# A change to a kernel

A Trainium2 kernel in raw Bass for eight cores. Each change is traced through the code before it is run; then its result is given, and at the end why.

## The inputs

From the reference program:

~~~python
kernel_name = 'mk_seq_postln_d1_jaxref_1024_7bf56a'
~~~

The reference program's inputs, by name, type and shape, before any split over the cores:

~~~text
L0_attn_h: float32 [8, 4096, 1024]
L0_attn_W_dkv: float32 [1024, 128]
L0_attn_b_dkv: float32 [128]
L0_attn_W_dq: float32 [1024, 128]
L0_attn_b_dq: float32 [128]
L0_attn_W_uk: float32 [128, 768]
L0_attn_b_uk: float32 [768]
L0_attn_W_uv: float32 [128, 1024]
L0_attn_b_uv: float32 [1024]
L0_attn_W_uq: float32 [128, 768]
L0_attn_b_uq: float32 [768]
L0_attn_W_qr: float32 [128, 256]
L0_attn_b_qr: float32 [256]
L0_attn_W_kr: float32 [1024, 256]
L0_attn_b_kr: float32 [256]
L0_attn_W_o: float32 [1024, 1024]
L0_attn_b_o: float32 [1024]
L0_ffn_kernel: float32 [1024, 1024]
L0_ffn_bias: float32 [1024]
L0_ffn_a: float32 [1024, 16]
L0_ffn_b: float32 [16, 1024]
~~~

## The kernel

This version passes the check below. Parts that the changes do not touch are left out, as marked.

~~~python
import numpy as np
import ml_dtypes
import concourse.bass as bass
import concourse.mybir as mybir
from concourse.bass_utils import run_bass_kernel_spmd
from contextlib import ExitStack
F32 = mybir.dt.float32
BF16 = mybir.dt.bfloat16
AF = mybir.ActivationFunctionType
ALU = mybir.AluOpType
AX = mybir.AxisListType
bfdt = ml_dtypes.bfloat16
D = 1024
H = 16
NP = H // 2
RANK = 16
MAGIC = 12582912.0
def _host_layout(inp, S):
# ... lines 19 to 54 left out
    cosT = np.zeros((128, S), f32)
    sinT = np.zeros((128, S), f32)
    for h in range(16):
        for j in range(8):
            r = 16 * j + h
            cosT[r] = cos4[:, j % 4]
            sinT[r] = (-sin4[:, j % 4]) if j < 4 else sin4[:, j % 4]
    bpad = np.zeros((128, 1024), f32)
    bpad[0:16] = np.asarray(inp["L0_ffn_b"], f32)
    return dict(
        Wq_cat=Wq_cat, bq_cat=bq_cat, Wk_cat=Wk_cat, bk_cat=bk_cat,
        Wqr_jm=Wqr_jm, bqr_jm=bqr_jm, Wkr_jm=Wkr_jm, bkr_jm=bkr_jm,
        cosT=cosT.astype(bfdt), sinT=sinT.astype(bfdt), bpad=bpad,
# ... lines 68 to 73 left out
        W_dkv=np.asarray(inp["L0_attn_W_dkv"], f32),
        W_dq=np.asarray(inp["L0_attn_W_dq"], f32),
        W_uv=np.asarray(inp["L0_attn_W_uv"], f32),
        W_o=np.asarray(inp["L0_attn_W_o"], f32),
        W_ffn=np.asarray(inp["L0_ffn_kernel"], f32),
        a_l=np.asarray(inp["L0_ffn_a"], f32),
# ... lines 80 to 86 stand in the diff
    "ld_wo0", "ld_wo1", "ld_wo2", "ld_wo3", "ld_wf0", "ld_wf1", "ld_wf2", "ld_wf3", "ld_wfk",
    "ld_x0", "ld_x1", "st_x0", "st_x1", "st_out0", "st_out1",
    "ld_xe0", "ld_xe1", "ld_xe2", "ld_xe3", "st_end",
    "init", "bias_in", "x1b_done", "bias_e",
    "mm_ckv", "mm_cq", "mm_kr", "mm_kn", "mm_v", "s_done", "pv_done", "mm_misc",
    "mm_oe", "tr_e", "mm_ze", "mm_fe",
    "ev_ckv", "ev_cq", "ev_kr", "ev_kn", "exp_done", "ln_rstd", "x1b_e", "x1t_e", "fin_e", "lnr_e",
    "rope_k", "ev_v", "rope_q", "ev_misc", "den_free", "rec_done", "nrm_done", "ln_dve",
    "wj_free", "wq1", "wqz", "wscl", "add_e", "bn_e", "mv_e", "x1_e", "z_e", "nb_e",
)
def build_program(S):
    NQT = S // 512
    NKC = S // 128
    NSP = S // 512
    NPAIR = NQT * NP
    NG = NPAIR * NKC
    TU = NP * NKC
    LAST = NQT - 1
    nc = bass.Bass("TRN2", target_bir_lowering=False)
    dr = {}
    def din(name, shape, dt=F32):
        dr[name] = nc.dram_tensor(name, list(shape), dt, kind="ExternalInput").ap()
    din("h", (S, D))
# ... lines 110 to 134 left out
    def scratch(name, shape, dt):
        return nc.dram_tensor(name, list(shape), dt, kind="Internal").ap()
    rotk_scr = scratch("rotk_scr", [256, S], BF16)
    rotq_scr = scratch("rotq_scr", [256, 1024], BF16)
    cq_scr = scratch("cq_scr", [128, S], BF16)
# ... lines 140 to 144 left out
    Ksb = sbt("Ksb", [128, NP * S], BF16)
    Vsb = sbt("Vsb", [128, NKC * 1024], BF16)
    Qsb = sbt("Qsb", [128, NP * 512], BF16)
# ... lines 148 to 152 left out
    wq_sb = sbt("wq_sb", [128, 1024], BF16)
    wqr_sb = sbt("wqr_sb", [128, 256], BF16)
    a_sb = sbt("a_sb", [128, 128], BF16)
    bpad_sb = sbt("bpad_sb", [128, 1024], BF16)
    bo_sb = sbt("bo_sb", [128, 1024], BF16)
    bf_sb = sbt("bf_sb", [128, 1024], BF16)
    ident_sb = sbt("ident_sb", [128, 128], BF16)
    ones_sb = sbt("ones_sb", [128, 32], BF16)
    cq_sb = sbt("cq_sb", [128, 512], BF16)
    cos_sb = sbt("cos_sb", [128, 512], BF16)
    sin_sb = sbt("sin_sb", [128, 512], BF16)
    qra = sbt("qra", [128, 512], BF16)
    qrs = sbt("qrs", [128, 512], BF16)
    qrc = sbt("qrc", [128, 512], BF16)
    rec = sbt("rec", [128, 256], F32)
    rbc = sbt("rbc", [128, 512], F32)
    zb_sb = sbt("zb_sb", [128, 128], BF16)
    bdkv_sb = sbt("bdkv_sb", [128, 1], F32)
    bdq_sb = sbt("bdq_sb", [128, 1], F32)
    bqc_sb = sbt("bqc_sb", [128, NP], F32)
    bkc_sb = sbt("bkc_sb", [128, NP], F32)
    bqr_sb = sbt("bqr_sb", [128, 2], F32)
    bkr_sb = sbt("bkr_sb", [128, 2], F32)
# ... lines 176 to 187 left out
    def bank(b):
        return PS[:, 512 * b:512 * (b + 1)]
# ... lines 190 to 203 left out
    hTb = (osb[:, 0:4096], osb[:, 4096:8192], wbuf[:, 0:4096], wbuf[:, 4096:8192])
    Xb = X.ap().bitcast(BF16)
    wdkv_sb, wdq_sb, wkr_sb = Xb[:, 0:1024], Xb[:, 1024:2048], Xb[:, 2048:4096]
    wk_sb, wuv_sb, buv_sb = Psb[:, 0:1024], Psb[:, 1024:2048], Psb[:, 2048:3072]
# ... lines 208 to 216 stand in the diff
    x1be = [Vsb[:, 1024 * i:1024 * (i + 1)] for i in range(4)]
# ... lines 218 to 223 stand in the diff
    for T in range(NQT):
        qt, nx = T - 1, T + 1
        tail, more = T > 0, nx < NQT
        seq = []
        if tail:
            seq.append((4, ("qp", T, 7)))
# ... lines 230 to 235 left out
        if more:
            for k in range(2):
                seq.append((106, ("qr", nx, k)))
            seq.append((112, ("qp", nx, 0)))
            seq.append((112, ("qp", nx, 1)))
        if tail:
            seq.append((114, ("tr", qt, 3)))
        if more:
            seq.append((112, ("qp", nx, 2)))
# ... lines 245 to 255 left out
        for lo, st in seq:
# ... lines 257 to 285 left out
    misc_no = {}
# ... lines 287 to 290 left out
    for p in range(NP):
        misc_no["qp", 0, p] = n_misc
        n_misc += 1
    for tm, _, st in events:
        g = int(tm) // 256 * TU + int((tm % 256) * TU / 256)
        bg_at.setdefault(min(g, NG - 1), []).append(st)
    for g in sorted(bg_at):
        for st in bg_at[g]:
            if st[0] in ("qr", "qp", "tr", "z") or (st[0], st[-1]) in (("o", 3), ("f", 4)):
                misc_no[st] = n_misc
                n_misc += 1
    def misc_of(st):
        last = {"o": 3, "f": 4}
        return misc_no[st[:4] + (last[st[0]],)] if st[0] in last else misc_no[st]
# ... lines 305 to 307 left out
    for P in range(NPAIR):
        for k, off in enumerate((1, 2, 3, 4, 5, 5, 5 + max(1, NKC // 4 - 1))):
            ep_at.setdefault(min((P + 1) * NKC + off, NG), []).append((P, k))
    with ExitStack() as ctx:
# ... lines 312 to 317 stand in the diff
        ld_wo = [sem["ld_wo%d" % c] for c in range(4)]
        ld_wf = [sem["ld_wf%d" % c] for c in range(4)]
# ... lines 320 to 324 left out
        def _(sp):
            for nm, dst in (("ident", ident_sb), ("bdkv", bdkv_sb), ("bdq", bdq_sb),
                            ("bq_cat", bqc_sb), ("bk_cat", bkc_sb),
# ... lines 328 to 349 stand in the diff
                                 ).then_inc(sem["ld_tabq"], 16)
                if st[0] == "rope":
                    sp.wait_ge(sem["ev_misc"], misc_no["qr", qt, 1] + 1)
                    sp.dma_start(out=rotq_scr[128:256, 512 * par:512 * (par + 1)],
                                 in_=qrc[:, :]).then_inc(sem["st_rqc"], 16)
                    sp.wait_ge(sem["rope_q"], 5 * qt + 5)
                    sp.dma_start(out=rotq_scr[0:128, 512 * par:512 * (par + 1)],
                                 in_=qra[:, :]).then_inc(sem["st_rqa"], 16)
                if st[0] == "qp":
                    p = st[2]
                    sp.wait_ge(sem["st_rqc"], 16 * (qt + 1))
                    sp.wait_ge(sem["st_rqa"], 16 * (qt + 1))
                    sp.wait_ge(sem["ev_misc"], misc_no[st] + 1)
                    for r0, hh in ((48, 2 * p), (112, 2 * p + 1)):
                        src = rotq_scr[:, 512 * par:512 * (par + 1)].rearrange(
                            "(b j s) c -> b j s c", b=2, j=8)[:, :, hh:hh + 1, :].rearrange(
# ... lines 366 to 388 stand in the diff
                    src = rotk_scr[:, tau:tau + 512].rearrange(
                        "(bj p two) c -> bj p two c", p=NP, two=2)[:, :, odd, :]
# ... lines 391 to 399 stand in the diff
                    if P:
                        sp.wait_ge(sem["nrm_done"], P)
                    for hh in range(2):
                        for q in range(2):
                            for r in range(2):
                                sp.dma_start(
                                    out=rbc[64 * hh + 32 * r:64 * hh + 32 * (r + 1),
                                            256 * q:256 * (q + 1)],
                                    in_=rec[64 * hh + 32 * q:64 * hh + 32 * (q + 1), :]
                                ).then_inc(sem["ld_rec"], 16)
            def tail_step(st):
                if st[0] == "xl":
# ... lines 412 to 420 left out
                    if ph == 1:
                        src = dr["h"][512 * qt + 128 * sub:512 * qt + 128 * (sub + 1), :]
                    else:
                        sp.wait_ge(st_x[sub % 2], 16 * (2 * qt + sub // 2 + 1))
                        src = x1_scr[128 * sub:128 * (sub + 1), :]
                    sp.dma_start(out=Xt(n), in_=src).then_inc(ld_x[n % 2], 16)
# ... lines 427 to 436 left out
                if st[0] == "wl":
# ... lines 438 to 442 left out
                    else:
                        sp.wait_ge(sem["mm_kr"], 2 * NSP)
                        sp.wait_ge(sem["mm_cq"], NSP)
# ... lines 446 to 458 left out
            for g in range(NG + 1):
# ... lines 460 to 473 left out
                if g == xe_at:
                    sp.wait_ge(sem["s_done"], xe_at)
                    for i in range(4):
                        sp.dma_start(out=XE[i], in_=dr["h"][512 * LAST + 128 * i:
# ... lines 478 to 485 left out
            sp.wait_ge(st_out[0], 16 * 2 * LAST)
            sp.wait_ge(st_out[1], 16 * 2 * LAST)
# ... lines 488 to 517 stand in the diff
            gp.memset(eps_sb[:, :], 1e-5).then_inc(sem["init"], 1)
            gp.memset(zb_sb[:, :], 0.0).then_inc(sem["init"], 1)
            gp.memset(ones_sb[:, :], 1.0).then_inc(sem["init"], 1)
            for s in range(2, NSP):
                load_h(s)
            gp.dma_start(out=a_sb[:, :].rearrange("p (c n) -> p c n", n=RANK),
                         in_=dr["a_l"].rearrange("(c p) n -> p c n", p=128)
                         ).then_inc(sem["ld_tail"], 16)
            gp.dma_start(out=bpad_sb[:, :], in_=dr["bpad"]).then_inc(sem["ld_tail"], 16)
            gp.wait_ge(sem["ld_krot"], 32 * NSP)
            for half in range(2):
                gp.dma_start(
                    out=wo_p[:, 4096 * half:4096 * (half + 1)].rearrange("p (j k) -> p j k", k=1024),
                    in_=dr["W_o"][512 * half:512 * (half + 1), :].rearrange("(j p) k -> p j k", p=128)
                ).then_inc(sem["st_wo"], 16)
            gp.wait_ge(sem["rope_k"], 5 * NSP)
            gp.dma_start(out=bo_sb[:, :], in_=dr["b_o"].partition_broadcast(128)
                         ).then_inc(sem["ld_tail"], 16)
            gp.dma_start(out=bf_sb[:, :], in_=dr["b_ffn"].partition_broadcast(128)
                         ).then_inc(sem["ld_tail"], 16)
            def tail_step(st):
                if st[0] == "xl":
# ... lines 540 to 544 left out
                    gp.tensor_tensor(Xt(n), Xt(n), (bo_sb if ph == 1 else bf_sb)[:, :], op=ALU.add
                                     ).then_inc(sem["bias_in"], 1)
                if st[0] == "la":
# ... lines 548 to 551 left out
                    gp.tensor_tensor(vare[:, :], mv[:, 1:2], eps_sb[:, 0:1], op=ALU.add
# ... lines 553 to 556 left out
                if st[0] == "ap" and st[2] == 1:
# ... lines 558 to 562 left out
                    elif sub:
                        gp.wait_ge(sem["mm_misc"], misc_no["tr", qt, sub - 1] + 1)
                    else:
                        gp.wait_ge(sem["mm_misc"], misc_no["tr", qt - 1, 3] + 1)
                    gp.tensor_copy(x1b[:, :], Xt(n)).then_inc(sem["x1b_done"], 1)
                if st[0] == "wo":
                    qt, c = st[1:]
                    if qt < 0:
                        gp.wait_ge(sem["st_wo"], 32)
                        gp.wait_ge(sem["mm_cq"], NSP)
                    else:
                        gp.wait_ge(sem["mm_misc"], misc_no["f", qt, 3, 1, 4] + 1)
                    gp.dma_start(out=wbuf[:, 2048 * c:2048 * (c + 1)],
                                 in_=wo_p[:, 2048 * c:2048 * (c + 1)]).then_inc(ld_wo[c], 16)
                if st[0] == "wf":
                    qt, c = st[1:]
                    gp.wait_ge(sem["st_wf"], 128)
                    gp.wait_ge(sem["mm_misc"], misc_no["o", qt, 3, 1, 3] + 1)
# ... lines 581 to 586 left out
            gp.memset(Vsb[:, 4096:4608], 0.0).then_inc(sem["init"], 1)
            for i in range(4):
                gp.wait_ge(ld_xe[i], 16)
                gp.wait_ge(sem["ld_tail"], 64)
                gp.tensor_tensor(XE[i], XE[i], bo_sb[:, :], op=ALU.add).then_inc(sem["bias_e"], 1)
            for i in range(4):
                gp.wait_ge(sem["x1_e"], i + 1)
                gp.tensor_tensor(XE[i], XE[i], bf_sb[:, :], op=ALU.add).then_inc(sem["bias_e"], 1)
        @block.tensor
# ... lines 596 to 669 stand in the diff
                    sub, half, c2 = st[2:]
                    if c2 == 0:
                        pe.wait_ge(sem["ev_misc"], misc_of(st))
                    for c in (2 * c2, 2 * c2 + 1):
                        if sub == 0 and half == 0:
                            pe.wait_ge(sem["nrm_done"], NP * qt + c + 1)
                            if c % 2 == 0:
                                pe.wait_ge(ld_wo[c2], 16 * (qt + 1))
                        m = pe.matmul(bank(7), osb_tok(qt, sub, c),
# ... lines 679 to 682 left out
                if st[0] == "tr":
                    sub = st[2]
                    pe.wait_ge(sem["ev_misc"], misc_no[st])
# ... lines 686 to 690 left out
                if st[0] == "z":
                    sub = st[2]
                    pe.wait_ge(sem["ev_misc"], misc_no[st])
# ... lines 694 to 699 left out
                if st[0] == "f":
                    sub, half, c2 = st[2:]
                    if c2 == 0:
                        pe.wait_ge(sem["ev_misc"], misc_of(st))
                    if sub == 0 and half == 0 and c2 < 4:
                        pe.wait_ge(ld_wf[c2], 16 * (qt + 1))
                    for c in range(2 * c2, min(8, 2 * c2 + 2)):
                        pe.matmul(bank(7), osb_tok(qt, sub, c),
                                  wbuf[:, 1024 * c + 512 * half:1024 * c + 512 * (half + 1)],
                                  start=(c == 0), stop=False)
                    if c2 == 4:
                        pe.matmul(bank(7), zb_sb[:, :], bpad_sb[:, 512 * half:512 * (half + 1)],
                                  start=False, stop=True).then_inc(sem["mm_misc"], 1)
            def scores(g):
                qt, p, kc = g // TU, (g // NKC) % NP, g % NKC
                b0 = 1024 * (g % 2)
                if g == 0:
# ... lines 717 to 725 stand in the diff
                    pe.wait_ge(ld_qr[p], 32 * (qt + 1))
                for hh in range(2):
                    rows = slice(64 * hh, 64 * (hh + 1))
                    k0 = S * p + 128 * kc
                    m = pe.matmul(PS[:, b0 + 512 * hh:b0 + 512 * (hh + 1)],
                                  Ksb[rows, k0:k0 + 128], Qsb[rows, 512 * p:512 * (p + 1)],
                                  tile_position=(64 * hh, 0))
                m.then_inc(sem["s_done"], 1)
            def values(g):
# ... lines 735 to 740 stand in the diff
                    pe.wait_ge(sem["exp_done"], u + 1)
                    p0 = 1024 * (u % 4)
                    for j in range(4):
                        v0 = 1024 * (u % NKC) + 128 * p + 32 * j
                        pe.matmul(PS[32 * j:32 * (j + 1), b0:b0 + 512], Vsb[:, v0:v0 + 32],
# ... lines 746 to 769 left out
            pe.wait_ge(sem["ev_misc"], n_misc)
            for i in range(4):
                for half in range(2):
                    for c in range(8):
                        if i == 0 and half == 0:
                            pe.wait_ge(sem["nrm_done"], NP * LAST + c + 1)
# ... lines 776 to 795 left out
            def ffn(i):
                if i == 0:
                    pe.wait_ge(sem["ld_wfk"], 64)
                for half in range(2):
                    if half:
                        pe.wait_ge(sem["z_e"], i + 1)
                    for c in range(8):
                        pe.matmul(bank(2 * i + half), osb_tok(LAST, i, c),
# ... lines 804 to 807 left out
                    pe.matmul(bank(2 * i + half), zbe[i], bpad_sb[:, 512 * half:512 * (half + 1)],
                              start=False, stop=True).then_inc(sem["mm_fe"], 1)
            for i in range(5):
                if i < 4:
                    turn(i)
                    lora(i)
                if i >= 1:
# ... lines 815 to 852 stand in the diff
            cell = [wjs[:, 32 * i:32 * (i + 1)] for i in range(4)]
            def inv_std(i, ph):
# ... lines 855 to 857 left out
                act.activation(cell[i][:, c0 + 14:c0 + 15], cell[i][:, c0 + 13:c0 + 14], AF.Ln,
                               bias=eps_sb[:, 0:1]).then_inc(sem["lnr_e"], 1)
# ... lines 860 to 862 left out
            for i in range(5):
                if i < 4:
                    inv_std(i, 0)
                    act.wait_ge(sem["nb_e"], i + 1)
                    act.activation(x1be[i], XE[i], AF.Identity, bias=cell[i][:, 14:15],
# ... lines 868 to 874 left out
            for i in range(4):
                inv_std(i, 1)
                act.wait_ge(sem["nb_e"], 4 + i + 1)
                for hf in range(2):
                    act.activation(XE[i][:, 512 * hf:512 * (hf + 1)],
                                   XE[i][:, 512 * hf:512 * (hf + 1)], AF.Identity,
                                   bias=cell[i][:, 30:31], scale=cell[i][:, 31:32]
# ... lines 882 to 893 stand in the diff
                qt = st[1]
                if st[0] == "qr":
                    blk = st[2]
                    dve.wait_ge(sem["mm_misc"], misc_no[st] + 1)
                    if qt:
# ... lines 899 to 940 stand in the diff
                    dve.wait_ge(sem["pv_done"], (P + 1) * NKC)
                    if P:
                        dve.wait_ge(sem["ld_rec"], 128 * P)
                    dve.tensor_copy(rec[:, :], PS[:, 3072:3328]).then_inc(sem["den_free"], 1)
                if 1 <= k <= 4:
# ... lines 946 to 948 left out
                    dve.reciprocal(rec[:, cols], rec[:, cols]).then_inc(sem["rec_done"], 1)
                if k == 6:
                    dve.wait_ge(sem["ld_rec"], 128 * (P + 1))
                    if qt >= 2 and p == 0:
                        dve.wait_ge(sem["mm_misc"], misc_no["f", qt - 2, 3, 1, 4] + 1)
                    dve.tensor_tensor(osb_pair(qt, p), bank(4 + P % 2), rbc[:, :], op=ALU.mult
# ... lines 955 to 961 left out
            def tail_step(st):
                if (st[0], st[-1]) in (("o", 3), ("f", 4)):
# ... lines 964 to 968 left out
                    dve.tensor_tensor(Xh(n, half), bank(7), Xh(n, half), op=ALU.add
                                      ).then_inc(sem["ev_misc"], 1)
                    dve.wait_ge(sem["ev_misc"], m + 1)
# ... lines 972 to 977 left out
                if st[0] == "tr":
                    qt, sub = st[1:]
                    dve.wait_ge(sem["mm_misc"], misc_no[st] + 1)
                    dve.tensor_copy(osb_sub(qt, sub),
                                    PSb[:, 7168:8192].rearrange("p (c t) -> p c t", t=128)
                                    ).then_inc(sem["ev_misc"], 1)
                if st[0] == "z":
                    qt, sub = st[1:]
                    dve.wait_ge(sem["mm_misc"], misc_no[st] + 1)
                    if qt == 0 and sub == 0:
                        dve.wait_ge(sem["init"], 4)
                    dve.tensor_copy(zb_sb[0:16, :], PS[0:16, 3584:3712]).then_inc(sem["ev_misc"], 1)
                if st[0] == "wj":
# ... lines 991 to 999 left out
                    if j >= 8:
                        dve.wait_ge(sem["wscl"], 4)
                        dve.tensor_scalar(Xt(j), Xt(j), scl[:, 2:3], MAGIC, op0=ALU.mult,
# ... lines 1003 to 1010 stand in the diff
                                          op1=ALU.mult).then_inc(sem["wqz"], 1)
                if st[0] == "ws":
# ... lines 1013 to 1020 left out
            for g in range(NG + 1):
                for P, k in ep_at.get(g, ()):
                    ep_step(P, k)
                for st in bg_at.get(g, ()):
                    if st[0] in ("qr", "qp", "rope"):
                        q_step(st)
# ... lines 1027 to 1083 left out
def kernel(**inputs):
    h_all = np.asarray(inputs["L0_attn_h"], np.float32)
    B, S, _ = h_all.shape
# ... lines 1087 to 1098 left out
~~~

## The check

Each version is built for the chip and then run in the instruction-level simulator with its race detector on. The run must end, and the outputs must be finite and agree with the reference within bounds. A version can fail by a data race, a semaphore race, a deadlock, NaN or inf, wrong values, a read of memory that it has not written, or a refusal by the build. The simulator fills memory that was never written with NaN and refuses most reads of bytes that still belong to an earlier tile.

## Change 1, to the kernel above

~~~diff
--- before.py
+++ after.py
@@ -80,7 +80,7 @@
     )
 SEMS = (
     "ld_small", "ld_buv", "ld_wdkv", "ld_wdq", "ld_wkr", "ld_wk", "ld_wuv", "ld_wq", "ld_tail",
-    "ld_ht0", "ld_ht1", "ld_ht2", "ld_ht3", "ld_tabk", "ld_tabq", "st_cq0", "st_cq1", "st_rk",
+    "ld_ht0", "ld_ht1", "ld_ht2", "ld_ht3", "ld_tabk0", "ld_tabk1", "ld_h0", "ld_tabq", "st_cq0", "st_cq1", "st_rk",
     "ld_krot", "ld_cq", "st_rqa", "st_rqc",
     "ld_qr0", "ld_qr1", "ld_qr2", "ld_qr3", "ld_qr4", "ld_qr5", "ld_qr6", "ld_qr7",
     "ld_rec", "st_wo", "st_wf", "ld_wj0", "ld_wj1", "st_max", "ld_max",
@@ -208,9 +208,16 @@
     ckv_sb = (Psb[:, 3072:3584], Psb[:, 3584:4096])
     cqst = (x1b[:, 0:512], x1b[:, 512:1024])
     rbcb = rbc.ap().bitcast(BF16)
-    kra, krs = rbcb[:, 0:512], rbcb[:, 512:1024]
-    krc = rec.ap().bitcast(BF16)
-    kcos, ksin = bo_sb[:, 0:512], bf_sb[:, 0:512]
+    krs = rbcb[:, 512:1024]
+    v_last = 1024 * (NKC - 4)
+    kra = (Vsb[:, v_last:v_last + 512], rbcb[:, 0:512])
+    krc = (Vsb[:, v_last + 512:v_last + 1024], rec.ap().bitcast(BF16))
+    kcos = (bo_sb[:, 0:512], bo_sb[:, 512:1024])
+    ksin = (bf_sb[:, 0:512], bf_sb[:, 512:1024])
+    def ht_total(s):
+        return 32 * (s // 4 + 1) - (16 if s % 4 == 0 else 0)
+    def cq_stores(s):
+        return s // 2 if s % 2 == 0 else s // 2 + 1
     KsbF = Ksb.ap().bitcast(F32)
     wfk = Ksb[:, 0:8192]
     XE = [KsbF[:, 4096 + 1024 * i:4096 + 1024 * (i + 1)] for i in range(4)]
@@ -218,6 +225,8 @@
     zbe = [Vsb[:, 4096 + 128 * i:4096 + 128 * (i + 1)] for i in range(4)]
     wfk_at = LAST * TU + NKC * 8192 // S
     xe_at = LAST * TU + NKC * 16384 // S
+    q0_at = [(s, k) for s in range(1, NSP + 1) for k in ((0, 2) if NSP > 4 else (0, 2, 4))][:10]
+    q0_steps = [("qr", 0, 0), ("qr", 0, 1)] + [("qp", 0, p) for p in range(NP)]
     events = []
     def at(tile, t, st):
         events.append((tile * 256 + t, len(events), st))
@@ -312,6 +321,7 @@
         sem = {n: ctx.enter_context(nc.semaphore(n)) for n in SEMS}
         block = ctx.enter_context(nc.Block())
         ld_ht = [sem["ld_ht%d" % b] for b in range(4)]
+        ld_tabk = (sem["ld_tabk0"], sem["ld_tabk1"])
         st_cq = (sem["st_cq0"], sem["st_cq1"])
         ld_qr = [sem["ld_qr%d" % p] for p in range(8)]
         ld_wj = (sem["ld_wj0"], sem["ld_wj1"])
@@ -328,22 +338,20 @@
                             ("bqr_jm", bqr_sb), ("bkr_jm", bkr_sb)):
                 sp.dma_start(out=dst[:, :], in_=dr[nm]).then_inc(sem["ld_small"], 16)
             def tables_k(s):
-                if s:
-                    sp.wait_ge(sem["rope_k"], 5 * s)
-                sp.dma_start(out=kcos, in_=dr["cosT"][:, 512 * s:512 * (s + 1)]
-                             ).then_inc(sem["ld_tabk"], 16)
-                sp.dma_start(out=ksin, in_=dr["sinT"][:, 512 * s:512 * (s + 1)]
-                             ).then_inc(sem["ld_tabk"], 16)
+                sp.dma_start(out=kcos[s % 2], in_=dr["cosT"][:, 512 * s:512 * (s + 1)]
+                             ).then_inc(ld_tabk[s % 2], 16)
+                sp.dma_start(out=ksin[s % 2], in_=dr["sinT"][:, 512 * s:512 * (s + 1)]
+                             ).then_inc(ld_tabk[s % 2], 16)
             def q_step(st):
                 qt, par = st[1], st[1] % 2
                 tau = 512 * qt
                 if st[0] == "ql":
-                    sp.wait_ge(st_cq[par], 16 * (qt // 2 + 1))
                     if qt:
+                        sp.wait_ge(st_cq[par], 16 * cq_stores(qt))
                         sp.wait_ge(sem["mm_misc"], misc_no["qp", qt - 1, 7] + 1)
                         sp.wait_ge(sem["rope_q"], 5 * qt)
-                    sp.dma_start(out=cq_sb[:, :], in_=cq_scr[:, tau:tau + 512]
-                                 ).then_inc(sem["ld_cq"], 16)
+                        sp.dma_start(out=cq_sb[:, :], in_=cq_scr[:, tau:tau + 512]
+                                     ).then_inc(sem["ld_cq"], 16)
                     sp.dma_start(out=cos_sb[:, :], in_=dr["cosT"][:, tau:tau + 512]
                                  ).then_inc(sem["ld_tabq"], 16)
                     sp.dma_start(out=sin_sb[:, :], in_=dr["sinT"][:, tau:tau + 512]
@@ -366,23 +374,8 @@
                             "b j s c -> (b j s) c")
                         sp.dma_start(out=Qsb[r0:r0 + 16, 512 * p:512 * (p + 1)], in_=src
                                      ).then_inc(ld_qr[p], 16)
-            Q0 = [("ql", 0), ("rope", 0)] + [("qp", 0, p) for p in range(NP)]
-            tables_k(0)
-            for s in range(NSP):
+            def rot_load(s):
                 tau = 512 * s
-                sp.wait_ge(sem["ev_kr"], 2 * s + 2)
-                sp.dma_start(out=rotk_scr[128:256, tau:tau + 512], in_=krc
-                             ).then_inc(sem["st_rk"], 16)
-                sp.wait_ge(sem["ev_cq"], s + 1)
-                sp.dma_start(out=cq_scr[:, tau:tau + 512], in_=cqst[s % 2]
-                             ).then_inc(st_cq[s % 2], 16)
-                sp.wait_ge(sem["rope_k"], 5 * s + 5)
-                sp.dma_start(out=rotk_scr[0:128, tau:tau + 512], in_=kra
-                             ).then_inc(sem["st_rk"], 16)
-                if s + 1 < NSP:
-                    tables_k(s + 1)
-                if s == 1:
-                    q_step(Q0[0])
                 sp.wait_ge(sem["st_rk"], 32 * (s + 1))
                 sp.wait_ge(sem["ev_kn"], 8 * (s + 1))
                 for r0, odd in ((48, 0), (112, 1)):
@@ -391,9 +384,35 @@
                     dst = Ksb[r0:r0 + 16, 0:NP * S].rearrange("r (p c) -> r p c", c=S)[
                         :, :, tau:tau + 512]
                     sp.dma_start(out=dst, in_=src).then_inc(sem["ld_krot"], 16)
+            tables_k(0)
+            tables_k(1)
+            for s in range(NSP):
+                tau = 512 * s
+                sp.wait_ge(sem["ev_kr"], 2 * s + 2)
+                sp.dma_start(out=rotk_scr[128:256, tau:tau + 512], in_=krc[s % 2]
+                             ).then_inc(sem["st_rk"], 16)
+                sp.wait_ge(sem["rope_k"], 5 * s + 5)
+                sp.dma_start(out=rotk_scr[0:128, tau:tau + 512], in_=kra[s % 2]
+                             ).then_inc(sem["st_rk"], 16)
+                if s + 2 < NSP:
+                    tables_k(s + 2)
+                if s:
+                    sp.wait_ge(sem["ev_cq"], s + 1)
+                    sp.dma_start(out=cq_scr[:, tau:tau + 512], in_=cqst[s % 2]
+                                 ).then_inc(st_cq[s % 2], 16)
+                    rot_load(s - 1)
+                if s == 0:
+                    q_step(("ql", 0))
                 if s == 2:
-                    for st in Q0[1:]:
-                        q_step(st)
+                    q_step(("rope", 0))
+                if s >= 3:
+                    for p in range(NP):
+                        if q0_at[2 + p][0] == s - 1 or (s == 3 and q0_at[2 + p][0] < s - 1):
+                            q_step(("qp", 0, p))
+            rot_load(NSP - 1)
+            for p in range(NP):
+                if q0_at[2 + p][0] >= NSP - 1:
+                    q_step(("qp", 0, p))
             def ep_step(P, k):
                 if k == 5:
                     sp.wait_ge(sem["rec_done"], 4 * (P + 1))
@@ -488,30 +507,31 @@
             sp.wait_ge(sem["st_end"], 16 * 8)
         @block.gpsimd
         def _(gp):
-            gp.dma_start(out=wdkv_sb, in_=dr["W_dkv"].rearrange("(c p) n -> p c n", p=128)
-                         ).then_inc(sem["ld_wdkv"], 16)
             def load_h(s):
                 b = s % 4
                 if s >= 4:
                     gp.wait_ge(sem["mm_cq"], s - 3)
                 if s >= 2:
-                    gp.wait_ge(ld_ht[(s - 2) % 4], 32 * ((s - 2) // 4 + 1))
+                    gp.wait_ge(ld_ht[(s - 2) % 4], ht_total(s - 2))
                 for k in range(2):
                     gp.dma_start(
                         out=hTb[b][:, 2048 * k:2048 * (k + 1)].rearrange("p (c t) -> p c t", t=512),
                         in_=dr["hT"][512 * k:512 * (k + 1), 512 * s:512 * (s + 1)].rearrange(
-                            "(c p) t -> p c t", p=128)).then_inc(ld_ht[b], 16)
+                            "(c p) t -> p c t", p=128)
+                    ).then_inc(sem["ld_h0"] if s == 0 and k == 0 else ld_ht[b], 16)
+            gp.dma_start(out=wdkv_sb, in_=dr["W_dkv"].rearrange("(c p) n -> p c n", p=128)
+                         ).then_inc(sem["ld_wdkv"], 16)
             load_h(0)
             gp.dma_start(out=wkr_sb.rearrange("p (c k) -> p c k", k=256),
                          in_=dr["Wkr_jm"].rearrange("(c p) k -> p c k", p=128)
                          ).then_inc(sem["ld_wkr"], 16)
             gp.dma_start(out=wdq_sb, in_=dr["W_dq"].rearrange("(c p) n -> p c n", p=128)
                          ).then_inc(sem["ld_wdq"], 16)
+            load_h(1)
             gp.dma_start(out=wk_sb, in_=dr["Wk_cat"]).then_inc(sem["ld_wk"], 16)
             gp.dma_start(out=wuv_sb, in_=dr["W_uv"]).then_inc(sem["ld_wuv"], 16)
             gp.dma_start(out=buv_sb, in_=dr["b_uv"].partition_broadcast(128)
                          ).then_inc(sem["ld_buv"], 16)
-            load_h(1)
             gp.dma_start(out=wq_sb[:, :], in_=dr["Wq_cat"]).then_inc(sem["ld_wq"], 16)
             gp.dma_start(out=wqr_sb[:, :], in_=dr["Wqr_jm"]).then_inc(sem["ld_wq"], 16)
             gp.memset(half_sb[:, :], -0.5).then_inc(sem["init"], 1)
@@ -596,74 +616,90 @@
         def _(pe):
             def q_step(st):
                 qt = st[1]
-                n = misc_no[st] if st[0] != "rope" else 0
+                n = misc_no[st]
+                out = bank(7) if qt else bank(1)
                 if st[0] == "qr":
                     blk = st[2]
                     if blk == 0:
-                        pe.wait_ge(sem["ld_cq"], 16 * (qt + 1))
-                        if qt == 0:
+                        if qt:
+                            pe.wait_ge(sem["ld_cq"], 16 * qt)
+                        else:
                             pe.wait_ge(sem["ld_wq"], 32)
-                            pe.wait_ge(sem["ev_v"], 24)
                     if n:
                         pe.wait_ge(sem["ev_misc"], n)
-                    pe.matmul(bank(7), wqr_sb[:, 128 * blk:128 * (blk + 1)], cq_sb[:, :]
+                    pe.matmul(out, wqr_sb[:, 128 * blk:128 * (blk + 1)], cq_sb[:, :]
                               ).then_inc(sem["mm_misc"], 1)
                 if st[0] == "qp":
                     p = st[2]
                     pe.wait_ge(sem["ev_misc"], n)
-                    pe.matmul(bank(7), wq_sb[:, 128 * p:128 * (p + 1)], cq_sb[:, :]
+                    pe.matmul(out, wq_sb[:, 128 * p:128 * (p + 1)], cq_sb[:, :]
                               ).then_inc(sem["mm_misc"], 1)
-            for s in range(NSP):
+            def ckv_mm(s):
                 hT = hTb[s % 4]
-                ckv = ckv_sb[s % 2]
-                pe.wait_ge(ld_ht[s % 4], 32 * (s // 4 + 1))
                 if s == 0:
                     pe.wait_ge(sem["ld_wdkv"], 16)
+                    pe.wait_ge(sem["ld_h0"], 16)
                 else:
                     pe.wait_ge(sem["ev_ckv"], s)
+                    pe.wait_ge(ld_ht[s % 4], ht_total(s))
                 for c in range(8):
+                    if s == 0 and c == 4:
+                        pe.wait_ge(ld_ht[0], ht_total(0))
                     m = pe.matmul(bank(0), wdkv_sb[:, 128 * c:128 * (c + 1)],
                                   hT[:, 512 * c:512 * (c + 1)], start=(c == 0), stop=(c == 7))
                 m.then_inc(sem["mm_ckv"], 1)
-                if s == 0:
-                    pe.wait_ge(sem["ld_wkr"], 16)
+            def kr_cq_mm(s, n):
+                hT, c = hTb[s % 4], n % 8
+                if n < 16:
+                    blk = n // 8
+                    if n == 0 and s == 0:
+                        pe.wait_ge(sem["ld_wkr"], 16)
+                    if c == 0 and s:
+                        pe.wait_ge(sem["ev_kr"], 2 * s - 1 + blk)
+                    m = pe.matmul(bank(2 + blk),
+                                  wkr_sb[:, 256 * c + 128 * blk:256 * c + 128 * (blk + 1)],
+                                  hT[:, 512 * c:512 * (c + 1)], start=(c == 0), stop=(c == 7))
+                    if c == 7:
+                        m.then_inc(sem["mm_kr"], 1)
                 else:
-                    pe.wait_ge(sem["ev_kr"], 2 * s)
-                for blk in range(2):
-                    for c in range(8):
-                        m = pe.matmul(bank(2 + blk),
-                                      wkr_sb[:, 256 * c + 128 * blk:256 * c + 128 * (blk + 1)],
-                                      hT[:, 512 * c:512 * (c + 1)], start=(c == 0), stop=(c == 7))
-                    m.then_inc(sem["mm_kr"], 1)
-                if s == 0:
-                    pe.wait_ge(sem["ld_wdq"], 16)
-                else:
-                    pe.wait_ge(sem["ev_cq"], s)
-                for c in range(8):
+                    if n == 16 and s == 0:
+                        pe.wait_ge(sem["ld_wdq"], 16)
+                    if n == 16 and s:
+                        pe.wait_ge(sem["ev_cq"], s)
+                        done = sum(1 for a, _ in q0_at if a <= s)
+                        pe.wait_ge(sem["ev_misc"], done)
                     m = pe.matmul(bank(1), wdq_sb[:, 128 * c:128 * (c + 1)],
                                   hT[:, 512 * c:512 * (c + 1)], start=(c == 0), stop=(c == 7))
-                m.then_inc(sem["mm_cq"], 1)
-                pe.wait_ge(sem["ev_ckv"], s + 1)
-                if s == 0:
+                    if c == 7:
+                        m.then_inc(sem["mm_cq"], 1)
+            def kv_mm(s, k):
+                ckv = ckv_sb[s % 2]
+                if k == 0:
+                    pe.wait_ge(sem["ev_ckv"], s + 1)
+                if s == 0 and k == 0:
                     pe.wait_ge(sem["ld_wk"], 16)
                     pe.wait_ge(sem["ld_wuv"], 16)
-                if s == 3:
-                    pe.wait_ge(sem["ev_misc"], 10)
+                if 8 * s + k >= 2:
+                    pe.wait_ge(sem["ev_kn"], 8 * s + k - 1)
+                pe.matmul(bank(4 + k % 2), wk_sb[:, 128 * k:128 * (k + 1)], ckv
+                          ).then_inc(sem["mm_kn"], 1)
+                i, half = k // 2, k % 2
+                if 8 * s + k >= 2:
+                    pe.wait_ge(sem["ev_v"], 8 * s + k - 1)
+                pe.matmul(bank(6 + half), ckv[:, 128 * i:128 * (i + 1)],
+                          wuv_sb[:, 512 * half:512 * (half + 1)]).then_inc(sem["mm_v"], 1)
+            for s in range(NSP + 1):
+                if s < NSP:
+                    ckv_mm(s)
                 for k in range(8):
-                    if 8 * s + k >= 2:
-                        pe.wait_ge(sem["ev_kn"], 8 * s + k - 1)
-                    pe.matmul(bank(4 + k % 2), wk_sb[:, 128 * k:128 * (k + 1)], ckv
-                              ).then_inc(sem["mm_kn"], 1)
-                    i, half = k // 2, k % 2
-                    if 8 * s + k >= 2:
-                        pe.wait_ge(sem["ev_v"], 8 * s + k - 1)
-                    pe.matmul(bank(6 + half), ckv[:, 128 * i:128 * (i + 1)],
-                              wuv_sb[:, 512 * half:512 * (half + 1)]).then_inc(sem["mm_v"], 1)
-                if s == 2:
-                    q_step(("qr", 0, 0))
-                    q_step(("qr", 0, 1))
-                    for p in range(NP):
-                        q_step(("qp", 0, p))
+                    if s:
+                        kv_mm(s - 1, k)
+                    if (s, k) in q0_at:
+                        pe.wait_ge(sem["ev_cq"], s)
+                        q_step(q0_steps[q0_at.index((s, k))])
+                    if s < NSP:
+                        for n in range(3 * k, 3 * k + 3):
+                            kr_cq_mm(s, n)
             def tail_step(st):
                 qt = st[1]
                 if st[0] == "o":
@@ -717,9 +753,10 @@
                     pe.wait_ge(sem["ev_ckv"], NSP)
                     pe.wait_ge(sem["ev_cq"], NSP)
                     pe.wait_ge(sem["ev_kr"], 2 * NSP)
-                    pe.wait_ge(sem["ev_kn"], 8 * NSP)
-                    pe.wait_ge(sem["ev_v"], 8 * NSP)
-                    pe.wait_ge(sem["ld_krot"], 32 * NSP)
+                    pe.wait_ge(sem["ev_misc"], 10)
+                if g < NKC and kc % 4 == 0:
+                    pe.wait_ge(sem["ev_kn"], 8 * (kc // 4 + 1))
+                    pe.wait_ge(sem["ld_krot"], 32 * (kc // 4 + 1))
                 if g >= 2:
                     pe.wait_ge(sem["exp_done"], g - 1)
                 if kc == 0:
@@ -735,6 +772,9 @@
                 P, p = g // NKC, (g // NKC) % NP
                 b0 = 2048 + 512 * (P % 2)
                 first, last = g % NKC == 0, g % NKC == NKC - 2
+                if g == 0:
+                    pe.wait_ge(sem["ev_kn"], 8 * NSP)
+                    pe.wait_ge(sem["ev_v"], 8 * NSP)
                 if first and P >= 2:
                     pe.wait_ge(sem["nrm_done"], P - 1)
                 for u in (g, g + 1):
@@ -815,38 +855,45 @@
                     ffn(i - 1)
         @block.scalar
         def _(act):
-            for s in range(NSP):
-                tau = 512 * s
-                act.wait_ge(sem["mm_ckv"], s + 1)
+            def kr_evac(s, blk):
+                if s >= 2:
+                    act.wait_ge(sem["st_rk"], 32 * (s - 1))
+                act.wait_ge(sem["mm_kr"], 2 * s + blk + 1)
+                act.activation((krc if blk else kra)[s % 2], bank(2 + blk), AF.Identity,
+                               bias=bkr_sb[:, blk:blk + 1]).then_inc(sem["ev_kr"], 1)
+            for s in range(NSP + 1):
                 if s == 0:
                     act.wait_ge(sem["ld_small"], 16 * 7)
-                if s >= 2:
-                    act.wait_ge(sem["mm_v"], 8 * (s - 1))
-                act.activation(ckv_sb[s % 2], bank(0), AF.Identity, bias=bdkv_sb[:, 0:1]
-                               ).then_inc(sem["ev_ckv"], 1)
-                if s:
-                    act.wait_ge(sem["st_rk"], 32 * s)
-                act.wait_ge(sem["mm_kr"], 2 * s + 1)
-                act.activation(kra, bank(2), AF.Identity, bias=bkr_sb[:, 0:1]
-                               ).then_inc(sem["ev_kr"], 1)
-                act.wait_ge(sem["mm_kr"], 2 * s + 2)
-                act.activation(krc, bank(3), AF.Identity, bias=bkr_sb[:, 1:2]
-                               ).then_inc(sem["ev_kr"], 1)
-                act.wait_ge(sem["mm_cq"], s + 1)
-                if s >= 2:
-                    act.wait_ge(st_cq[s % 2], 16 * (s // 2))
-                act.activation(cqst[s % 2], bank(1), AF.Identity, bias=bdq_sb[:, 0:1]
-                               ).then_inc(sem["ev_cq"], 1)
-                for p in range(NP):
-                    act.wait_ge(sem["mm_kn"], 8 * s + p + 1)
-                    act.activation(Ksb[:, S * p + tau:S * p + tau + 512], bank(4 + p % 2),
-                                   AF.Identity, bias=bkc_sb[:, p:p + 1]).then_inc(sem["ev_kn"], 1)
+                if s < NSP:
+                    act.wait_ge(sem["mm_ckv"], s + 1)
+                    if s >= 2:
+                        act.wait_ge(sem["mm_v"], 8 * (s - 1))
+                    act.activation(ckv_sb[s % 2], bank(0), AF.Identity, bias=bdkv_sb[:, 0:1]
+                                   ).then_inc(sem["ev_ckv"], 1)
+                for k in range(8):
+                    if s:
+                        t0 = S * k + 512 * (s - 1)
+                        act.wait_ge(sem["mm_kn"], 8 * (s - 1) + k + 1)
+                        act.activation(Ksb[:, t0:t0 + 512], bank(4 + k % 2), AF.Identity,
+                                       bias=bkc_sb[:, k:k + 1]).then_inc(sem["ev_kn"], 1)
+                    if s < NSP and k == 2:
+                        kr_evac(s, 0)
+                    if s < NSP and k == 5:
+                        kr_evac(s, 1)
+                if s < NSP:
+                    act.wait_ge(sem["mm_cq"], s + 1)
+                    if s >= 3:
+                        act.wait_ge(st_cq[s % 2], 16 * cq_stores(s - 2))
+                    act.activation(cqst[s % 2] if s else cq_sb[:, :], bank(1), AF.Identity,
+                                   bias=bdq_sb[:, 0:1]).then_inc(sem["ev_cq"], 1)
             for g in range(NG):
                 act.wait_ge(sem["s_done"], g + 1)
                 if g >= 4:
                     act.wait_ge(sem["pv_done"], g - 3)
                 if g == 0:
                     act.wait_ge(sem["init"], 4)
+                if g == 2:
+                    act.wait_ge(sem["ev_v"], 8 * NSP)
                 act.activation(Psb[:, 1024 * (g % 4):1024 * (g % 4 + 1)],
                                PS[:, 1024 * (g % 2):1024 * (g % 2 + 1)],
                                AF.Exp, scale=0.125).then_inc(sem["exp_done"], 1)
@@ -882,12 +929,14 @@
                                    ).then_inc(sem["fin_e"], 1)
         @block.vector
         def _(dve):
-            def rotate(a, sw, cos, sin, name, n0):
+            def rot_swap(a, sw, name):
                 dve.tensor_copy(sw[0:64, :], a[64:128, :]).then_inc(sem[name], 1)
                 dve.tensor_copy(sw[64:128, :], a[0:64, :]).then_inc(sem[name], 1)
+            def rot_mult(a, sw, cos, sin, name, n0):
                 dve.wait_ge(sem[name], n0 + 2)
                 dve.tensor_tensor(a, a, cos, op=ALU.mult).then_inc(sem[name], 1)
                 dve.tensor_tensor(sw, sw, sin, op=ALU.mult).then_inc(sem[name], 1)
+            def rot_add(a, sw, name, n0):
                 dve.wait_ge(sem[name], n0 + 4)
                 dve.tensor_tensor(a, a, sw, op=ALU.add).then_inc(sem[name], 1)
             def q_step(st):
@@ -899,42 +948,53 @@
                         dve.wait_ge(sem["st_rqc" if blk else "st_rqa"], 16 * qt)
                     if qt == 0 and blk == 0:
                         dve.wait_ge(sem["ld_small"], 16 * 7)
-                    dve.tensor_scalar((qrc if blk else qra)[:, :], bank(7), bqr_sb[:, blk:blk + 1],
+                    dve.tensor_scalar((qrc if blk else qra)[:, :], bank(7 if qt else 1), bqr_sb[:, blk:blk + 1],
                                       None, op0=ALU.add).then_inc(sem["ev_misc"], 1)
                 if st[0] == "rope":
                     dve.wait_ge(sem["ld_tabq"], 32 * (qt + 1))
                     dve.wait_ge(sem["ev_misc"], misc_no["qr", qt, 0] + 1)
                     if qt:
                         dve.wait_ge(sem["rope_q"], 5 * qt)
-                    rotate(qra[:, :], qrs[:, :], cos_sb[:, :], sin_sb[:, :], "rope_q", 5 * qt)
+                    rot_swap(qra[:, :], qrs[:, :], "rope_q")
+                    rot_mult(qra[:, :], qrs[:, :], cos_sb[:, :], sin_sb[:, :], "rope_q", 5 * qt)
+                    rot_add(qra[:, :], qrs[:, :], "rope_q", 5 * qt)
                 if st[0] == "qp":
                     p = st[2]
                     dve.wait_ge(sem["mm_misc"], misc_no[st] + 1)
                     if qt:
                         dve.wait_ge(sem["s_done"], ((qt - 1) * NP + p + 1) * NKC)
-                    dve.tensor_scalar(Qsb[:, 512 * p:512 * (p + 1)], bank(7), bqc_sb[:, p:p + 1],
+                    dve.tensor_scalar(Qsb[:, 512 * p:512 * (p + 1)], bank(7 if qt else 1), bqc_sb[:, p:p + 1],
                                       None, op0=ALU.add).then_inc(sem["ev_misc"], 1)
-            for s in range(NSP):
-                dve.wait_ge(sem["ev_kr"], 2 * s + 1)
-                dve.wait_ge(sem["ld_tabk"], 32 * (s + 1))
-                if s:
-                    dve.wait_ge(sem["rope_k"], 5 * s)
-                rotate(kra, krs, kcos, ksin, "rope_k", 5 * s)
-                if s == 0:
+            def v_evac(s, k):
+                i, half = k // 2, k % 2
+                if s == 0 and k == 0:
                     dve.wait_ge(sem["ld_buv"], 16)
+                if s == NSP - 1 and k == 0:
+                    dve.wait_ge(sem["st_rk"], 32 * s)
+                dve.wait_ge(sem["mm_v"], 8 * s + k + 1)
+                v0 = 1024 * (4 * s + i) + 512 * half
+                dve.tensor_tensor(Vsb[:, v0:v0 + 512], bank(6 + half),
+                                  buv_sb[:, 512 * half:512 * (half + 1)], op=ALU.add
+                                  ).then_inc(sem["ev_v"], 1)
+            for s in range(NSP + 1):
+                a, n0 = kra[s % 2], 5 * s
                 for k in range(8):
-                    i, half = k // 2, k % 2
-                    dve.wait_ge(sem["mm_v"], 8 * s + k + 1)
-                    v0 = 1024 * (4 * s + i) + 512 * half
-                    dve.tensor_tensor(Vsb[:, v0:v0 + 512], bank(6 + half),
-                                      buv_sb[:, 512 * half:512 * (half + 1)], op=ALU.add
-                                      ).then_inc(sem["ev_v"], 1)
-                if s == 2:
-                    q_step(("qr", 0, 0))
-                    q_step(("qr", 0, 1))
-                    q_step(("rope", 0))
-                    for p in range(NP):
-                        q_step(("qp", 0, p))
+                    if s:
+                        v_evac(s - 1, k)
+                    if (s, k) in q0_at:
+                        q_step(q0_steps[q0_at.index((s, k))])
+                    if s < NSP and k == 3:
+                        dve.wait_ge(sem["ev_kr"], 2 * s + 1)
+                        if s:
+                            dve.wait_ge(sem["rope_k"], n0)
+                        rot_swap(a, krs, "rope_k")
+                    if s < NSP and k == 4:
+                        dve.wait_ge(ld_tabk[s % 2], 32 * (s // 2 + 1))
+                        rot_mult(a, krs, kcos[s % 2], ksin[s % 2], "rope_k", n0)
+                    if s < NSP and k == 5:
+                        rot_add(a, krs, "rope_k", n0)
+                    if s == 1 and k == 7:
+                        q_step(("rope", 0))
             def ep_step(P, k):
                 qt, p = P // NP, P % NP
                 if k == 0:
@@ -1003,8 +1063,8 @@
                                           op1=ALU.add).then_inc(sem["wq1"], 1)
                         dve.wait_ge(sem["wq1"], j - 7)
                         if j == 8:
-                            dve.wait_ge(st_cq[0], 16 * ((NSP + 1) // 2))
-                            dve.wait_ge(st_cq[1], 16 * (NSP // 2))
+                            dve.wait_ge(st_cq[0], 16 * cq_stores(NSP - 2))
+                            dve.wait_ge(st_cq[1], 16 * cq_stores(NSP - 1))
                         else:
                             dve.wait_ge(sem["st_wf"], 16 * (j - 8))
                         dve.tensor_scalar(x1b[:, :], Xt(j), MAGIC, scl[:, 1:2], op0=ALU.subtract,
~~~

### Trace

1. Hunks in order.
- SEMS: `ld_tabk` splits into `ld_tabk0/1`; `ld_h0` is new.
- Buffers: `kra`, `krc`, `kcos`, `ksin` become pairs; `kra[0]`/`krc[0]` lie in the last four V chunks; `ht_total` and `cq_stores` are new.
- `q0_at` schedules the ten tile-0 Q steps.
- SP: `tables_k` by parity; `ql` for tile 0 skips the `cq_sb` load; `rot_load` is delayed by one tile; qp rotations are spread.
- Pool: `load_h` uses `ld_h0`, and `load_h(1)` moves earlier.
- PE: tile s's kr/cq matmuls interleave with tile s-1's kv matmuls; tile-0 Q uses bank 1.
- `scores`: `ev_kn` and `ld_krot` are waited on per four chunks; `values` waits for all of `ev_kn` and `ev_v`.
- ACT: same interleave; the first cq goes to `cq_sb`; exp g=2 waits `ev_v`.
- DVE: rotate is cut in three; `v_evac` and Q steps interleave; the `st_cq` totals change.

2. Sizes. `XE` reaches KsbF column 8192, and Ksb has 4*S fp32 columns, so S is at least 2048 and NSP at least 4. For NSP=4, `q0_at` is (1,0),(1,2),(1,4),(2,0),(2,2),(2,4),(3,0),(3,2),(3,4),(4,0). For NSP=8 it ends at (5,2).

3. `ht_total`: s=0 gives 16, s=1 gives 32, s=4 gives 48. Buffer 0 receives 16 on `ld_ht0` from tile 0 (its other half goes to `ld_h0`), then 32 from tile 4: 48. PE waits `ld_h0` 16 before c=0 and `ld_ht[0]` 16 before c=4. Tile 4 is loaded only after `mm_cq` 1. These counts are exact.

4. Bank 1. Is it shared unsafely by cq and tile-0 Q? A Q step at (s,k) waits `ev_cq` s, so tile s-1's cq has left the bank. Each step waits `ev_misc` n. The cq matmul of tile s starts at n=16, in k=5, after `ev_misc` reaches the number of steps with a<=s: 3, 6, 9 for NSP=4. The last step k is 4, so they precede it on PE. `scores` waits `ev_misc` 10. Closed.

5. Banks 2 to 7. Block blk of kr waits `ev_kr` 2s-1+blk, which is precisely the previous evacuation of that bank. kn and v wait for their entry two back. Banks 4 to 7 are then guarded before `values` by `ev_kn` and `ev_v` 8*NSP.

6. Deadlock between PE, ACT and DVE? ACT takes kr block 0 after kn k=2 and needs n=7, which PE issues in k=2; PE's kn k=5 is the first that needs ACT's k=3. Block 1 needs n=15 at k=5, and PE's k=7 needs only kn k=5, evacuated before block 1. DVE's swap at k=3 needs `ev_kr` 2s+1; PE first needs v k=3, done before it, at k=5. SP's `ql` needs nothing at tile 0; its rope needs DVE's (1,2) steps and the stage-1 rope. No cycle.

7. `cq_stores`: tile 0 is never stored. s=3 gives st_cq1 16*cq_stores(1)=16; s=4 gives st_cq0 16*cq_stores(2)=16; tile 2's `ql` waits st_cq0 16. Each counts that parity's stores in full up to the tile it needs. `ld_cq` 16*qt also matches the skipped load. Tile-0 Q reads `cq_sb`, written by ACT before `ev_cq` 1.

8. Tables. Parity s%2 waits 32*(s//2+1): tile 0 32, tile 1 32, tile 2 64. `tables_k(2)` is issued after `rope_k` 5, which follows the waits of tile 0. Exact.

9. `kra[0]`/`krc[0]` alias V chunks NKC-4 onward, columns v_last to v_last+1023, hence only chunk NKC-4. `v_evac(NSP-1,0)` waits `st_rk` 32*(NSP-1), intended to cover the stores of tiles up to NSP-2. That depends on what `st_rk` counts mean.

10. `st_rk`. SP tile s issues `krc[s%2]` (+16), waits `rope_k` 5s+5, issues `kra[s%2]` (+16), and only afterwards calls `rot_load(s - 1)`, whose line is `sp.wait_ge(sem["st_rk"], 32 * (s + 1))` with s-1 as argument, so 32*s. At s=1: tile 0 gives 32, tile 1 gives 32 more, all issued before the wait for 32. Could tile 1's increments fill it in place of tile 0's? Something would have to make tile 1's stores start after tile 0's stores completed. Tile 1's stores wait `ev_kr` 4 and `rope_k` 10. `kr_evac` waits on `st_rk` only `if s >= 2`, and the DVE rotation waits `ev_kr`, `rope_k`, `ld_tabk`. None waits on tile 0's stores. Before the change `rot_load`'s wait covered every issued increment and ACT waited `st_rk` 32*s; both orderings are gone.

11. Does the common SP queue order them? The Trainium skill (DMA: Bandwidth & Descriptors) states that completion is not FIFO per issuing engine, and that two DMAs in flight sharing one semaphore let a wait pass before the earlier has landed. So the wait for 32 may pass with tile 0's `rotk_scr` rows unlanded, and the following DMA then reads DRAM still being written. At s=2 the same occurs: wait 64 with 96 issued. The last, `rot_load(NSP-1)`, is exact.

12. The same counter at ACT: `kr_evac(s)` waits 32*(s-1), at s=2 32. By then `krc[1]` of tile 1 may be issued since `ev_kr` 4 is met, so 48 or 64 increments can fill it. Step 9's DVE wait is exposed in the same way.

13. `ld_krot`. `pe.wait_ge(sem["ld_krot"], 32 * (kc // 4 + 1))` at kc=0 asks for 32 while later tiles' loads may be in flight: `rot_load(1)` is not ordered after the completion of `rot_load(0)`. The old wait was for the full 32*NSP. A second partial wait.

14. Remaining places. Exp writes Psb: g=0 and 1 replace wk and wuv after PE's reads; g=2 replaces buv after `ev_v`. Qsb rotation: for NSP=4 SP does p0 to p3 at s=3 and p4 to p7 after the loop, each once; for NSP=8 all are done by s=6. Rbc and rec reuse follows the pv chain. All close.

15. Forecast. Banks, tables, hT counts and engine order hold. The earliest fault is `st_rk` in `rot_load(0)`: a wait for 32 with 64 issued increments from unordered DMAs, on every schedule of the program text. It is a wait that different increments can meet; the data race on `rotk_scr` is its consequence, and timing would probably still give right values. The similar splitting of `ld_tabk` and `ld_h0` fits such waits being checked. A semaphore race is expected, with passing possible only if the detector takes one queue as completing in order.

Verdict before the run: it fails with a semaphore race (chance of passing: 13 in 100).

### Result

The version failed with a semaphore race.

~~~text
SemaphoreRace: SP (I-73) waits for semaphore $119 st_rk >= 32, which can be met by SP (I-58) (incremented it to 16), SP (I-60) (incremented it to 32) and also by SP (I-66) (incremented it to 48), SP (I-68) (incremented it to 64): on hardware the wait may pass after either.
~~~

## Trying a fix

Step 10 found it: I-73 is the `st_rk` 32 wait of `rot_load(0)`; tile 0's stores raise it to 32, tile 1's to 64. Ordering each tile's stores behind the previous tile's completion also settles step 12's waits. The `ld_krot` loads of step 13 need the same ordering.

~~~diff
--- before.py
+++ after.py
@@ -378,4 +378,6 @@
                 tau = 512 * s
                 sp.wait_ge(sem["st_rk"], 32 * (s + 1))
+                if s:
+                    sp.wait_ge(sem["ld_krot"], 32 * s)
                 sp.wait_ge(sem["ev_kn"], 8 * (s + 1))
                 for r0, odd in ((48, 0), (112, 1)):
@@ -389,4 +391,6 @@
             for s in range(NSP):
                 tau = 512 * s
+                if s:
+                    sp.wait_ge(sem["st_rk"], 32 * s)
                 sp.wait_ge(sem["ev_kr"], 2 * s + 2)
                 sp.dma_start(out=rotk_scr[128:256, tau:tau + 512], in_=krc[s % 2]
~~~

Before tile s is stored, exactly 32*s increments of `st_rk` have been issued, so later ones follow all that the SP, ACT and DVE waits count. The new `ld_krot` wait does this for the chunked waits in `scores`. Both waits ask only for DMAs already issued, so no deadlock follows. The remaining risk is a second fault, such as a reuse of the staging buffers in left-out lines. Chance of passing: 83 in 100.

The patched version passed the check.

The pass confirms that the two added orderings leave no wait that the check reports. No run tested the `ld_krot` hunk alone, so its need is not proven by a run. The patch cures the fault. It gives up an overlap: one tile's stores, and one `rot_load`, can no longer be in flight with those before. The split of buffers and the interleaving stay. The patched version was not run on a chip.

## Why change 1 failed

The rule is that of the Trainium skill's page on DMA: when two DMAs in flight share a semaphore, a wait for the earlier one's count alone can pass before that DMA has landed, since the later one's engine completions can fill the count. A wait for the full count of both is safe, as is an order that puts the later DMA after that wait or after the earlier DMA's completion. Before the change, SP waited for every issued increment before the next tile's stores, and ACT waited `32 * s` before it refilled the staging buffers. By that page a chip could read `rotk_scr` before tile 0's rows land (not run).

The trace in hindsight. The forecast was right. Steps 10 and 11 decided it, and the message gives the same counts. The result settles the doubt in step 15 about a detector that takes one queue as completing in order. Steps 12 and 13 remain unreported by the runs, though the patched version covers both.

To carry over. For each DMA completion wait, count every increment of that semaphore that can be issued before the wait passes, from whichever engine: if the sum exceeds the awaited value and nothing orders the uncounted DMAs after the wait or after the counted ones' completion, the wait does not prove that the earlier data has landed.
